# A change to a kernel

A Trainium2 kernel in raw Bass. Each change is traced through the code before it is run; then its result is given, and at the end why.

## The inputs

The reference program's inputs, by name, type and shape:

~~~text
x: float32 [16, 512, 256]
ctx_512: float32 [16, 1601, 128]
g_xattn: float32 [1]
g_ffn: float32 [1]
L0_xattn_Wk: float32 [256, 256]
L0_xattn_bk: float32 [256]
L0_xattn_Wq: float32 [256, 256]
L0_xattn_bq: float32 [256]
L0_xattn_Wv: float32 [256, 256]
L0_xattn_bv: float32 [256]
L0_xattn_Wck: float32 [128, 256]
L0_xattn_bck: float32 [256]
L0_xattn_Wcq: float32 [256, 256]
L0_xattn_bcq: float32 [256]
L0_xattn_Wcv: float32 [128, 256]
L0_xattn_bcv: float32 [256]
L0_xattn_Wp: float32 [256, 256]
L0_xattn_bp: float32 [256]
L0_ffn_Wg: float32 [256, 32]
L0_ffn_W1: float32 [32, 256, 128]
L0_ffn_W2: float32 [32, 128, 256]
L0_ffn_W3: float32 [32, 256, 128]
L0_ffn_Ws1: float32 [256, 256]
L0_ffn_Ws2: float32 [256, 256]
L0_ffn_Ws3: float32 [256, 256]
~~~

## The kernel

This version passes the check below. Parts that the changes do not touch are left out, as marked.

~~~python
from contextlib import ExitStack
import numpy as np
import concourse.bass as bass
from concourse import mybir
F32 = mybir.dt.float32
BF16 = mybir.dt.bfloat16
I32 = mybir.dt.int32
U32 = mybir.dt.uint32
ALU = mybir.AluOpType
ACT = mybir.ActivationFunctionType
AX = mybir.AxisListType
PARTS = "PFMLX"
class Event:
    def __init__(self, sem, by=1, **events):
        self.sem, self.by = sem, by
# ... lines 16 to 18 left out
        self.kind, self.b, self.loops = kind, b, loops
        self.starts = {}
        self.first, self.last = kind == "F", kind == "L"
# ... lines 22 to 38 left out
class Engine:
# ... lines 40 to 42 left out
    def wait_ge(self, ev, part, i, alone=False):
        key = (ev, part)
        if self.seen.get(key, -(10**9)) >= i:
            return
        self.seen[key] = i
        value = part.start(ev) + i * ev.by
        if isinstance(value, int) and value <= 0:
            return
        assert isinstance(value, int) or (ev.n["P"] + ev.n["F"] + i) > 0
        self.e.wait_ge(ev.sem, value)
        if (self.alone or alone) and not isinstance(value, int):
            self.e.sem_inc(self.spare, 1)
# ... lines 55 to 63 left out
T, C, TC, CC, H, D = 512, 256, 1601, 128, 16, 16
NQ, KC = T // 128, C // 128
NCT = (TC + 127) // 128
REST = TC - 128 * (NCT - 1)
VE = D + 1
VW = 8 * VE
E, K = 32, 4
# ... lines 71 to 77 stand in the diff
    ch, r = divmod(n, SLOTS // 2)
    v, r = divmod(r, NCT + NQ)
    return (ch, v, "cross", r) if r < NCT else (ch, v, "self", r - NCT)
def shape_of(kind, kt):
    if kind == "cross":
# ... lines 83 to 93 stand in the diff
def stack_items(g):
    return [("stack", g, kind) for kind in PIECES]
def value_items(ch):
    return [("value", ch, 4 * i, min(4, NCT - 4 * i)) for i in range(4)] + [("value", ch, NCT, NQ)]
FINISH = ([("xr",), ("bias",)] + [("outproj", q) for q in range(NQ)] + [("norm2",)] + [("trans", "xn2", kc) for kc in range(KC)]
          + [("router",)] + [("hidden", m) for m in range(KC)] + [("shared", q) for q in range(NQ)])
# ... lines 100 to 112 stand in the diff
                + max_items(0)[0] + [("whole", 0), ("shift", 0)] + split_items(1)]
    if kind == "X":
        f = FINISH
        return [[x] for x in f[:2] + [("spread",), ("experts", 3)] + f[2:10] + ROUTE + [("bounds",), ("fill", 0), ("table",)] + f[10:12]
                + [("fill", 1)] + f[12:] + SCATTER]
    out, load = [[] for _ in range(2 * HALF)], [0.0] * (2 * HALF)
    def deal(at, places, items, cost):
        for n, it in zip(places, items, strict=True):
# ... lines 121 to 132 stand in the diff
            due += level - load[n]
            while i < len(items) and (due >= costs[i] / 2 or n == hi - 1):
                out[n].append(items[i])
                due -= costs[i]
# ... lines 137 to 157 stand in the diff
    if more:
        deal(0, (84, 88, 92), stack_items(0), 0.0)
        deal(0, (118, 122, 126), stack_items(1), 0.0)
    at = 0
    for q in range(1, 5 if more else 4):
# ... lines 163 to 170 stand in the diff
    def __init__(self, kind):
        self.kind, self.items = kind, plan(kind)
        self.bank, self.turn, self.number, self.uses = {}, {}, {}, [0] * RB
        n = 0
        for here in self.items:
            for it in here:
                for i in range(BANKS.get(it[0], 0)):
                    self.bank[it, i], self.turn[it, i], self.number[it, i] = n % RB, self.uses[n % RB] + 1, n + 1
                    self.uses[n % RB] += 1
                    n += 1
        self.entries = n
PLANS = {kind: Plan(kind) for kind in PARTS}
# ... lines 183 to 189 stand in the diff
        def sb(name, shape, dt=F32):
            return ctx.enter_context(nc.sbuf_tensor(name, shape, dt))
        wq = sb("wq", [128, KC, C])
        wk = sb("wk", [128, KC, C])
        wv = sb("wv", [128, KC, C])
# ... lines 195 to 201 left out
        ws2 = sb("ws2", [128, KC, C])
        bcol = sb("bcol", [128, 4, 2])
        bvb = sb("bvb", [128, C])
        bcvb = sb("bcvb", [128, C])
# ... lines 206 to 215 stand in the diff
        SW = T + TC - 2 * 512 + 1
        split = [sb(f"split{i}", [128, 3 * SW], BF16) for i in range(2)]
        rest = sb("rest", [128, 2, 512])
        prob = sb("prob", [128, 2, 4, 512])
        xa = sb("xa", [128, NQ, C])
        xt = sb("xt", [128, KC, T])
        ct = sb("ct", [128, TC])
        yg = sb("yg", [128, 2, T])
        oc = sb("oc", [128, 2, T])
        num = sb("num", [128, 2, T])
        den = sb("den", [128, 2, T])
# ... lines 227 to 233 left out
        pmx = sb("pmx", [128, 4, NQ, 4])
        mc = [sb(f"mc{i}", [128, 32]) for i in range(2)]
        mr = sb("mr", [32, 2, 128], BF16)
        ps = ctx.enter_context(nc.psum_tensor("scores", [128, SB, 512], F32))
        pm = ctx.enter_context(nc.psum_tensor("ring", [128, RB, 512], F32))
        po = ctx.enter_context(nc.psum_tensor("outs", [128, 512], F32))
# ... lines 240 to 248 left out
        ones = sb("ones", [128, 128], BF16)
# ... lines 250 to 273 left out
        def event(name, by=1, **n):
            return Event(ctx.enter_context(nc.semaphore(f"s_{name}")), by, **n)
        def each(n):
            return dict(F=n, M=n, L=n)
        scored = event("scored", **each(4 * SLOTS))
        summed = event("summed", **each(SLOTS))
        ring = event("ring", **{k: p.entries for k, p in PLANS.items()})
        freed = [event(f"freed{k}", **{kind: p.uses[k] for kind, p in PLANS.items()}) for k in range(RB)]
        exped = event("exped", **each(4 * SLOTS))
# ... lines 283 to 291 left out
        guess = event("guess", P=1, F=1, M=2, L=1, X=1)
        ln1 = event("ln1", P=4, F=4, M=4)
        xn2 = event("xn2", M=4, L=4, X=4)
        inverse = event("inverse", **each(4))
# ... lines 296 to 302 stand in the diff
        blanked = event("blanked", X=4)
        low = event("low", P=14, F=14, M=14)
        newton = event("newton", P=16, F=16, M=32, L=16, X=16)
        biased = event("biased", M=4, L=4, X=4)
# ... lines 307 to 312 left out
        loaded = event("loaded", 16, P=LOADS)
        x_in = event("x_in", 16, P=1, F=1, M=1)
        ctx_in = event("ctx_in", 16, P=1, F=1, M=1)
        xr_in = event("xr_in", 16, M=1, L=1, X=1)
# ... lines 317 to 325 stand in the diff
        zeroed = event("zeroed", 16, M=1, L=1, X=1)
        walled = event("walled", 16, L=30, X=10)
        filled = event("filled", 16, X=E + 1)
        tab_in = event("tab_in", 16, X=2 * NC2)
# ... lines 330 to 333 left out
        def full(eng, part, it, i=0):
            eng.wait_ge(ring, part, PLANS[part.kind].number[it, i])
        def read(eng, part, it, i=0, **how):
            p = PLANS[part.kind]
            eng.wait_ge(freed[p.bank[it, i]], part, p.turn[it, i], **how)
        def bank_of(part, it, i=0):
            return PLANS[part.kind].bank[it, i]
        def free_of(part, it, i=0):
            return freed[bank_of(part, it, i)].sem
# ... lines 343 to 354 left out
        def fill(eng, rows):
# ... lines 356 to 362 left out
        row_no = lambda g: min(g, 1)
        stats_no = lambda part, which: 1 if which == "x1" or part.kind in "PF" else 2
        def pe_program(eng):
            pe = Engine(eng, spare["pe"])
            def take(part, it, i=0):
                k, turn = PLANS[part.kind].bank[it, i], PLANS[part.kind].turn[it, i]
                pe.wait_ge(freed[k], part, turn - 1)
                return pm[:, k, :]
            def scores(part, n, pair):
                ch, v, kind, kt = slot_of(n)
# ... lines 373 to 386 stand in the diff
                last = kt == (NCT if kind == "cross" else NQ) - 1
                if kind == "cross":
                    pe.wait_ge(exped, part, 4 * n + 4)
                else:
# ... lines 391 to 393 left out
                if n == 0:
                    for k in range(RB):
                        pe.wait_ge(freed[k], part, 0)
                if n == SLOTS // 2:
                    for it in value_items(1):
                        read(pe, part, it)
                for j in range(4):
                    hl = 4 * v + j
                    mm = eng.matmul(po[32 * j:32 * j + 32, q0:T], vt[ch][0:m, VW * vi + VE * hl:VW * vi + VE * hl + 32],
                                    prob[0:m, n % 2, j, q0:T], start=kt == 0, stop=last)
                    if j == 3:
                        mm.then_inc(summed.sem, 1)
            def item(part, it):
                what = it[0]
                if what == "trans":
                    src, kc = it[1], it[2]
                    dst = take(part, it)
                    pe.wait_ge(ln1 if src == "ln1" else xn2, part, 4)
                    for q in range(NQ):
                        mm = eng.transpose(dst[:, 128 * q:128 * q + 128], xa[:, q, 128 * kc:128 * kc + 128], ident[:, :])
                        if q == NQ - 1:
                            mm.then_inc(ring.sem, 1)
                elif what == "split":
                    ch, kind = it[1], it[2]
                    i, wt_, n0, n, at, piece, no = split_of(ch, kind)
                    dst = take(part, it)
                    cs = slice(128 * ch, 128 * ch + 128)
                    if i == 3:
                        pe.wait_ge(ctx_in, part, 1)
                        eng.matmul(dst[:, 0:n], wck[:, cs], ct[:, n0:n0 + n], start=True, stop=True).then_inc(ring.sem, 1)
                    else:
                        for kc in range(KC):
                            read(pe, part, ("trans", "ln1", kc))
                        for kc in range(KC):
                            mm = eng.matmul(dst[:, 0:n], wt_[:, kc, cs], xt[:, kc, :], start=kc == 0, stop=kc == KC - 1)
                            if kc == KC - 1:
                                mm.then_inc(ring.sem, 1)
                elif what == "value":
                    ch, k0, nk = it[1:]
                    dst = take(part, it)
                    cs = slice(128 * ch, 128 * ch + 128)
                    if k0 >= NCT:
# ... lines 436 to 438 left out
                        for q in range(NQ):
                            for kc in range(KC):
                                mm = eng.matmul(dst[:, 128 * q:128 * q + 128], xt[:, kc, 128 * q:128 * q + 128], wv[:, kc, cs],
                                                start=kc == 0, stop=kc == KC - 1)
                                if q == NQ - 1 and kc == KC - 1:
                                    mm.then_inc(ring.sem, 1)
                    else:
                        pe.wait_ge(ctx_in, part, 1 if part.kind == "P" or ch == 0 else 0)
                        for i in range(nk):
                            r0 = 128 * (k0 + i)
                            n = min(128, TC - r0)
                            mm = eng.matmul(dst[0:n, 128 * i:128 * i + 128], ct[:, r0:r0 + n], wcv[:, cs], start=True, stop=True)
# ... lines 451 to 477 stand in the diff
                    pe.wait_ge(whole, part, shift_no(part, g), alone=True)
                    eng.transpose(dst[0:32, 0:128], mc[g % 2][:, :], ident[:, :]).then_inc(ring.sem, 1)
                elif what == "outproj":
                    q = it[1]
                    dst = take(part, it)
                    pe.wait_ge(mixed, part, 0)
                    for ch in range(2):
                        mm = eng.matmul(dst[:, 0:C], yg[:, ch, 128 * q:128 * q + 128], wp[:, ch, :], start=ch == 0, stop=ch == 1)
                        if ch == 1:
                            mm.then_inc(ring.sem, 1)
                elif what == "router":
                    dst = take(part, it)
                    for kc in range(KC):
                        read(pe, part, ("trans", "xn2", kc))
                    for q in range(NQ):
                        for kc in range(KC):
                            mm = eng.matmul(dst[:, E * q:E * q + E], xt[:, kc, 128 * q:128 * q + 128], wg[:, kc, :],
                                            start=kc == 0, stop=kc == KC - 1)
                            if q == NQ - 1 and kc == KC - 1:
                                mm.then_inc(ring.sem, 1)
                elif what == "hidden":
                    m = it[1]
                    for i, wt_ in ((0, ws1), (1, ws3)):
                        dst = take(part, it, i)
                        for kc in range(KC):
                            mm = eng.matmul(dst, wt_[:, kc, 128 * m:128 * m + 128], xt[:, kc, :], start=kc == 0, stop=kc == KC - 1)
                            if kc == KC - 1:
                                mm.then_inc(ring.sem, 1)
                elif what == "shared":
                    q = it[1]
                    dst = take(part, it)
                    for m in range(KC):
                        read(pe, part, ("hidden", m), 1)
                    for m in range(KC):
                        mm = eng.matmul(dst[:, 0:C], gates_of(part)[0][:, m, 128 * q:128 * q + 128], ws2[:, m, :], start=m == 0, stop=m == KC - 1)
                        if m == KC - 1:
                            mm.then_inc(ring.sem, 1)
                elif what == "spread":
                    for i in range(2):
                        dst = take(part, it, i)
                        pe.wait_ge(copied, part, 0)
                        eng.matmul(dst[64:128, :], sel[:, :], oc[:, i, :], start=True, stop=True).then_inc(ring.sem, 1)
                elif what == "table":
                    dst = take(part, it)
                    pe.wait_ge(tabled, part, 29)
                    eng.transpose(dst[0:2 * NC2, 0:128], tab.rearrange("p k c -> p (k c)"), ident[:, :]).then_inc(ring.sem, 1)
                elif what == "rank":
                    dst = take(part, it)
                    pe.wait_ge(routed, part, 30)
                    for q in range(NQ + 1):
                        for p in range(min(q, NQ - 1) + 1):
                            mm = eng.matmul(dst[:, E * q:E * q + E], (tri if p == q else ones)[:, :], mem[:, E * p:E * p + E],
                                            start=p == 0, stop=p == min(q, NQ - 1))
                            if q == NQ and p == NQ - 1:
                                mm.then_inc(ring.sem, 1)
            def run(part):
                items = PLANS[part.kind].items
                if part.kind in "PX":
                    for here in items:
                        for it in here:
                            item(part, it)
                    return
                for n in range(SLOTS):
                    for pair in range(2):
                        scores(part, n, pair)
                        for it in items[2 * n + pair]:
                            item(part, it)
                    if n or not part.first:
                        weighted(part, n - 1)
            start = Part("P", 0, B - 2)
            pe.wait_ge(loaded, start, LOADS)
            pe.wait_ge(consts, start, CONSTS)
            pe.wait_ge(setup, start, 4)
            run(start)
            pe.wait_ge(oned, start, 8)
            run(Part("F", 0, B - 2))
            for b in range(1, B - 1):
                run(Part("M", b, B - 2))
            run(Part("L", B - 1, B - 2))
            left = Part("X", B - 1, B - 2)
            weighted(left, -1)
            run(left)
        def act_program(eng):
            act = Engine(eng, spare["act"])
            held = {}
            def exps(part, n, pair):
                ch, v, kind, kt = slot_of(n)
                m, q0, _, _ = shape_of(kind, kt)
                for p in range(2):
                    i, j = 4 * n + 2 * pair + p, 2 * pair + p
                    act.wait_ge(scored, part, i + 1)
                    act.wait_ge(summed, part, n - 1)
                    eng.activation(prob[0:m, n % 2, j, q0:T], ps[0:m, i % SB, q0:T], ACT.Exp, scale=SCALE).then_inc(exped.sem, 1)
# ... lines 571 to 578 left out
            def item(part, it):
                what = it[0]
                if what == "trans":
                    src, kc = it[1], it[2]
# ... lines 583 to 585 left out
                    elif part.kind == "X":
                        act.wait_ge(ring, part, 0)
                    elif part.kind != "P":
                        full(act, part, value_items(1)[4])
                    eng.copy(xt[:, kc, :], pm[:, bank_of(part, it), :]).then_inc(free_of(part, it), 1)
# ... lines 591 to 602 left out
                elif what == "shift":
                    g = it[1]
                    full(act, part, it)
                    if part.kind != "P":
                        act.wait_ge(rowed[(g - 1) % 4], part, row_no((g - 1) % 4))
                    eng.activation(mr[:, 0, :], pm[0:32, bank_of(part, it), 0:128], ACT.Copy, scale=-1.0).then_inc(row0.sem, 1)
                elif what == "hidden":
# ... lines 610 to 618 left out
                    eng.activation(gates_of(part)[1][:, 0, :], pm[:, bank_of(part, it), :], ACT.Tanh, scale=0.5).then_inc(tanhed.sem, 1)
# ... lines 620 to 629 left out
            def run(part):
                items = PLANS[part.kind].items
                if part.kind in "PX":
                    for here in items:
                        for it in here:
                            item(part, it)
                    return
                for n in range(SLOTS):
                    for pair in range(2):
                        exps(part, n, pair)
                        for it in items[2 * n + pair]:
                            item(part, it)
                    if n or not part.first:
                        outs(part, n - 1)
# ... lines 644 to 654 stand in the diff
            act.wait_ge(setup, start, 4)
            run(start)
            run(Part("F", 0, B - 2))
            for b in range(1, B - 1):
# ... lines 659 to 663 left out
        def dve_program(eng):
            dve = Engine(eng, spare["dve"])
            def row_stats(part, src, which):
                at = 9 * (stats_no(part, which) - 1)
                for q in range(NQ):
                    eng.bn_stats(stat[:, q, :], src[:, q, :]).then_inc(ln.sem, 1)
# ... lines 670 to 678 left out
            def normalise(part, src, which, done):
                dve.wait_ge(newton, part, 16 * stats_no(part, which))
                for q in range(NQ):
                    eng.tensor_scalar(xa[:, q, :], src[:, q, :], mv[:, q, 0:1], rstd[:, q:q + 1], ALU.subtract, ALU.mult
                                      ).then_inc(done.sem, 1)
# ... lines 684 to 686 left out
            def step(part, no, op):
                dve.wait_ge(routed, part, no - 1)
                op().then_inc(routed.sem, 1)
            def tables(part):
                done = [0]
                def then(op):
                    op.then_inc(tabled.sem, 1)
                    done[0] += 1
                    dve.wait_ge(tabled, part, done[0])
# ... lines 696 to 709 left out
                last = a[:, E - 1:E]
# ... lines 711 to 724 left out
            def item(part, it):
                what = it[0]
                if what == "stats1":
                    dve.wait_ge(x_in, part, 1)
                    row_stats(part, xa, "x")
                elif what == "norm1":
                    normalise(part, xa, "x", ln1)
                elif what == "norm2":
# ... lines 733 to 752 stand in the diff
                    full(dve, part, it)
                    eng.tensor_copy(lgt[:, :, :], pm[:, bank_of(part, it), 0:E * NQ].rearrange("p (q e) -> p q e", e=E)
                                    ).then_inc(free_of(part, it), 1)
                elif what == "soft_a":
                    read(dve, part, ("router",))
# ... lines 758 to 761 left out
                    step(part, 1, lambda: eng.tensor_reduce(tot[:, 0:NQ], lgt[:, :, :], AX.X, ALU.max))
                    step(part, 2, lambda: eng.tensor_tensor(v3(sm), lgt[:, :, :], by_q(tot[:, 0:NQ]), ALU.subtract))
# ... lines 764 to 790 left out
                elif what == "spread":
                    for i in range(2):
                        full(dve, part, it, i)
                        eng.reciprocal(den[64:128, i, :], pm[64:128, bank_of(part, it, i), :]).then_inc(free_of(part, it, i), 1)
# ... lines 795 to 801 left out
                elif what == "table":
                    tables(part)
                    full(dve, part, it)
                    eng.tensor_copy(tabt[0:2 * NC2, :], pm[0:2 * NC2, bank_of(part, it), 0:128]).then_inc(free_of(part, it), 1)
                elif what == "rank":
                    full(dve, part, it)
                    src = pm[:, bank_of(part, it), :]
                    step(part, 31, lambda: eng.tensor_tensor(v3(place), v3(src[:, 0:E * NQ]), by_e(cnt[:, :]), ALU.add))
                    dve.wait_ge(routed, part, 31)
                    eng.tensor_tensor(cnt[:, :], cnt[:, :], src[:, E * NQ:E * NQ + E], ALU.add).then_inc(free_of(part, it), 1)
# ... lines 812 to 825 left out
            def second(part, it):
                what = it[0]
                if what == "split":
# ... lines 829 to 833 left out
                    eng.scalar_tensor_tensor(out=rest[:, no % 2, 0:n], in0=pm[:, bank_of(part, it), 0:n], scalar=bcol[:, i, ch:ch + 1],
                                             in1=first, op0=ALU.add, op1=ALU.subtract).then_inc(free_of(part, it), 1)
                    read(dve, part, it)
                    eng.tensor_copy(mid, rest[:, no % 2, 0:n]).then_inc(middle.sem, 1)
# ... lines 838 to 841 left out
                elif what == "value":
                    ch, k0, nk = it[1:]
# ... lines 844 to 847 left out
                    src = pm[0:n, bank_of(part, it), :]
# ... lines 849 to 882 left out
            def run(part):
                items = PLANS[part.kind].items
# ... lines 885 to 918 left out
        def pool_program(eng):
# ... lines 920 to 932 left out
            def mask(part, n):
                ch, v, kind, kt = slot_of(n)
                if kind == "self":
                    q0 = 128 * kt
                    pool.wait_ge(exped, part, 4 * n + 4)
                    eng.affine_select(out=prob[:, n % 2, :, q0:q0 + 128], in_=prob[:, n % 2, :, q0:q0 + 128],
                                      compare_op=ALU.is_ge, fill=0.0, base=0, pattern=[[0, 4], [1, 128]],
                                      channel_multiplier=-1).then_inc(masked.sem, 1)
            def sums(part, n):
# ... lines 942 to 951 left out
                for j in range(4):
                    eng.dma_start(num[64 * v + D * j:64 * v + D * j + D, :, :], oc[32 * j:32 * j + D, :, :]).then_inc(packed.sem, 16)
            def inverses_out(part, g):
                pool.wait_ge(inverse, part, g + 1)
                pool.wait_ge(spread, part, g)
                eng.dma_start(scr["inverses"].rearrange("j (r c) -> (j r) c", c=32), dsum[:, :]).then_inc(inv_out.sem, 16)
            def inverses_in(part, g):
# ... lines 959 to 961 left out
                eng.dma_start(den[64 * v:64 * v + 64, :, :].rearrange("p a n -> p (a n)"),
                              scr["inverses"].unsqueeze(1).broadcast_to([4, D, 2 * T])).then_inc(spread.sem, 16)
# ... lines 964 to 990 left out
            def second(part, it):
                what = it[0]
                if what == "split":
                    ch, kind = it[1], it[2]
                    i, wt_, n0, n, at, piece, no = split_of(ch, kind)
                    mid, last = (split[piece % 2][:, r * SW + at:r * SW + at + n] for r in (1, 2))
                    pool.wait_ge(middle, part, no + 1)
                    eng.tensor_tensor(last, rest[:, no % 2, 0:n], mid, ALU.subtract).then_inc(low.sem, 1)
                elif what == "outproj" and it[1] == NQ - 1:
                    inverse_root(part, "x1")
            def run(part):
                items = PLANS[part.kind].items
# ... lines 1003 to 1009 left out
                for n in range(SLOTS):
# ... lines 1011 to 1019 left out
                    for pair in range(2):
                        if pair == 1:
# ... lines 1022 to 1024 left out
                        left = items[2 * n + pair]
                        for it in left:
                            item(part, it)
                    if n or not part.first:
                        sums(part, n - 1)
# ... lines 1030 to 1045 stand in the diff
            eng.memset(cnt[:, :], 0.0).then_inc(consts.sem, 1)
            eng.iota(down[:, :], pattern=[[-1, E]], base=E, channel_multiplier=0,
                     allow_small_or_imprecise_dtypes=True).then_inc(consts.sem, 1)
            eng.iota(over[:, :], pattern=[[128, K * NQ]], base=dump, channel_multiplier=1,
                     allow_small_or_imprecise_dtypes=True).then_inc(consts.sem, 1)
            eng.iota(token[:, :], pattern=[[128, NQ]], base=0, channel_multiplier=1,
                     allow_small_or_imprecise_dtypes=True).then_inc(consts.sem, 1)
            eng.memset(zero[:, :], 0.0).then_inc(consts.sem, 1)
            eng.tensor_copy(sel[:, :].rearrange("p (j d) -> p j d", d=D),
                            ident[:, :].rearrange("p (j c) -> p j c", c=32)[:, :, D:D + 1].broadcast_to([128, 4, D])
                            ).then_inc(consts.sem, 1)
            pool.wait_ge(consts, start, CONSTS)
            pool.wait_ge(loaded, start, LOADS)
# ... lines 1059 to 1075 left out
        def sp_program(eng):
            sp = Engine(eng, spare["sp"], alone=True)
            def item(part, it):
                what = it[0]
                if what == "load_x":
# ... lines 1081 to 1083 left out
                    else:
                        sp.wait_ge(ring, part, 0)
                    eng.dma_start(xa[:, :, :], x[next_of(part)].rearrange("(q p) c -> p q c", p=128)).then_inc(x_in.sem, 16)
                elif what == "load_ctx":
                    if part.kind != "P":
                        full(sp, part, value_items(1)[3])
                    if part.fin:
                        sp.wait_ge(x1_out, part, 1)
                    eng.dma_start(ct[:, :], ctx_t[next_of(part)][:, 0:TC]).then_inc(ctx_in.sem, 16)
                elif what == "stack":
                    g, kind = it[1:]
                    ch, v = divmod(g, 2)
                    dst, parts, done, c0 = {"q": (qst, QP, stacked, 0), "ck0": (kst, KP, stacked, 0),
                                            "ck3": (kst, KP, stacked_rest, 2 * T)}[kind]
                    cn = cut_cols[kind]
                    if part.kind != "P":
# ... lines 1100 to 1109 stand in the diff
                    else:
                        full(sp, part, value_items(1)[3])
                    sp.wait_ge(x1_out, part, 0)
                    eng.dma_start(xr[:, :, :], x[fin_of(part)].rearrange("(q p) c -> p q c", p=128)).then_inc(xr_in.sem, 16)
                elif what == "norm2":
                    sp.wait_ge(xn2, part, 4)
                    eng.dma_start(tiles(scr["xn"], fin_of(part)), xa[:, :, :]).then_inc(xn_out.sem, 16)
                elif what == "fetch":
# ... lines 1118 to 1124 left out
                    eng.dma_start(xs3[:, :, 0:C], tiles(scr["xn"], fin_of(part))).then_inc(xs_in.sem, 16)
                elif what == "experts":
                    i = it[1]
                    sp.wait_ge(scored, part, 4 * (NCT + NQ) * (i + 1) if part.kind == "L" else 0)
                    for lo, hi in PLACES[i]:
# ... lines 1130 to 1136 left out
                        eng.dma_start(wall[:, lo:hi, at:at + C], w["W2"][lo:hi].rearrange("e p c -> p e c")).then_inc(walled.sem, 16)
# ... lines 1138 to 1152 left out
            def second(part, it):
                what = it[0]
                if what == "split" and it[2] in PIECES:
                    ch, kind = it[1], it[2]
                    i, wt_, n0, n, at, piece, no = split_of(ch, kind)
                    cn = cut_cols[kind]
                    sp.wait_ge(low, part, no + 1)
                    if part.kind != "P":
                        for g in range(2 * ch, 2 * ch + 2):
                            sp.wait_ge((stacked_rest if kind == "ck3" else stacked)[g], part, ch)
                    eng.dma_start(scr["parts"][ch, PIECES.index(kind)][:, :, 0:cn].rearrange("k p c -> p k c"),
                                  split[piece % 2][:, :].rearrange("p (k c) -> p k c", k=3)[:, :, 0:cn]
                                  ).then_inc(wrote[piece % 2].sem, 16)
                elif what == "shift":
                    g = it[1]
                    read(sp, part, it)
# ... lines 1169 to 1176 stand in the diff
                    eng.dma_start(tiles(scr["sums0"], fin_of(part)), xr[:, :, :]).then_inc(x1_out.sem, 16)
            def run(part):
                items = PLANS[part.kind].items
                left = []
                for here in items:
                    if part.kind in "PX":
                        for it in here:
# ... lines 1184 to 1196 left out
            for dst, src in ((wq, w["Wq"]), (wk, w["Wk"]), (wv, w["Wv"]), (wcq, w["Wcq"]),
                             (ws1, w["Ws1"]), (ws3, w["Ws3"]), (ws2, w["Ws2"]), (wg, w["Wg"]), (wp, w["Wp"])):
                eng.dma_start(dst[:, :, :], src.rearrange("(k p) n -> p k n", p=128)).then_inc(loaded.sem, 16)
# ... lines 1200 to 1209 left out
            sp.wait_ge(loaded, start, LOADS)
            sp.wait_ge(consts, start, CONSTS)
# ... lines 1212 to 1227 left out
def build_experts(nc, B, scr, wall, table):
    E, C, H, KC, GR = 32, 256, 128, 2, 256
# ... lines 1230 to 1233 left out
    with ExitStack() as ctx:
        def sb(name, shape, dt=F32):
            return ctx.enter_context(nc.sbuf_tensor(name, shape, dt))
        we = [sb(f"e_we{i}", [128, 2 * KC * H + C]) for i in range(UW)]
        ident = sb("e_ident", [128, 128])
# ... lines 1239 to 1249 left out
        py = [ctx.enter_context(nc.psum_tensor(f"e_py{i}", [128, 2, C], F32)) for i in range(2)]
        def event(name, by=1, **n):
            return Event(ctx.enter_context(nc.semaphore(f"e_{name}")), by, **n)
        four = dict(F=U, M=U, X=U)
        consts = event("consts", F=2)
# ... lines 1255 to 1268 left out
        def parts(eng, run):
# ... lines 1270 to 1273 left out
        def pe_program(eng):
# ... lines 1275 to 1284 left out
            def hidden(part, g):
# ... lines 1286 to 1289 left out
                for m in range(2):
                    for kc in range(KC):
                        c0 = H * (KC * m + kc)
# ... lines 1293 to 1461 left out
def build(nc, arrays, out):
    x, ctx_t = arrays["x"], arrays["ctx_t"]
    B, T, C = x.shape
    w = {k.split("_")[-1]: a for k, a in arrays.items() if k.startswith("L0_")}
    w["g_xattn"], w["g_ffn"] = arrays["g_xattn"], arrays["g_ffn"]
    E = w["Wg"].shape[1]
# ... lines 1468 to 1470 left out
    scr = {
# ... lines 1472 to 1478 left out
    with ExitStack() as ctx:
        TC, W = ctx_t.shape[2], 4 * 128 + C
        stacks = ctx.enter_context(nc.sbuf_tensor("stacks", [128, 2 * 8 * (3 * T + TC + 1)], BF16))
# ... lines 1482 to 1486 left out
def kernel(**inputs):
# ... lines 1488 to 1491 left out
    for name, value in inputs.items():
        value = np.asarray(value)
        if name == "ctx_512":
            name, value = "ctx_t", value.transpose(0, 2, 1)
# ... lines 1496 to 1503 left out
~~~

## The check

Each version is built for the chip and then run in the instruction-level simulator with its race detector on. The run must end, and the outputs must be finite and agree with the reference within bounds. A version can fail by a data race, a semaphore race, a deadlock, NaN or inf, wrong values, a read of memory that it has not written, or a refusal by the build. The simulator fills memory that was never written with NaN and refuses most reads of bytes that still belong to an earlier tile. The race detector takes semaphore waits and drains, with what follows from them, as order. Queue order serves between TensorE's matmuls and transposes, except in the row-tile case below; on another engine it does not order a compute instruction's write after an earlier compute instruction's read, whatever the distance. It also counts as data races, when nothing orders them, two engines on one PSUM bank and 32-partition quadrant, reads included; two matmuls from different row tiles of one tiling mode into one bank and quadrant; and two Pool instructions in which different Q7 cores both read or both write the same 16 partitions, the cores being counted from each operand's start partition. A wait on an engine's compute instruction covers its earlier compute instructions. Most reads of SBUF or PSUM bytes last written under another tensor's name are refused, padding included.

## Change 1, to the kernel above

~~~diff
--- before.py
+++ after.py
@@ -71,7 +71,7 @@
 SLOTS = 2 * 2 * (NCT + NQ)
 HALF = SLOTS
 RB, SB = 4, 3
-LOADS, CONSTS = 9 + 2 + 4 + 3 + 2, 14
+LOADS, CONSTS = 9 + 2 + 4 + 3 + 2, 19
 KINDS = ("cq", "q", "k", "ck0", "ck1", "ck2", "ck3")
 PIECES = ("q", "ck0", "ck3")
 def slot_of(n):
@@ -83,11 +83,11 @@
         return (128 if kt < NCT - 1 else REST), 0, kt, T + 128 * kt
     return 128, 128 * kt, NCT + kt, 128 * kt
 def max_items(g):
-    out = [("own", g, j, qt) for j in range(4) for qt in range(NQ)]
-    costs = [0.35 + 0.18 * qt for j in range(4) for qt in range(NQ)]
-    for j in range(4):
-        out += [("cross", g, j, qt, part) for qt in range(NQ) for part in range(3)] + [("rest", g, j)]
-        costs += [0.82] * (3 * NQ) + [0.46]
+    out = [("own", g, pair, qt) for pair in range(2) for qt in range(NQ)]
+    costs = [0.7 + 0.3 * qt for pair in range(2) for qt in range(NQ)]
+    for pair in range(2):
+        out += [("cross", g, pair, qt, part) for qt in range(NQ) for part in range(3)] + [("rest", g, pair)]
+        costs += [1.2] * (3 * NQ) + [0.8]
     return out, costs
 def split_items(ch):
     return [("split", ch, kind) for kind in KINDS]
@@ -100,13 +100,7 @@
 ROUTE = ([("fetch",), ("soft_a",), ("soft_b",)] + [(f, k) for k in range(K) for f in ("choose_a", "choose_b")]
          + [("rank",), ("pick",), ("rows_a",), ("rows_b",)])
 SCATTER = [("scatter", q, k) for q in range(NQ) for k in range(K)]
-DEFERRED = ("split", "value", "shift", "outproj", "hidden", "shared")
-MAXIMA = {
-    0: (5, 4, 1, 1, 4, 0, 1, 3, 2, 1, 3, 2, 4, 2, 2, 3, 2, 3, 2, 3, 2, 3, 3, 3, 3, 2, 2, 2),
-    28: (3, 2, 2, 1, 5, 5, 2, 3, 2, 1, 2, 1, 3, 2, 2, 2, 3, 2, 0, 2, 1, 0, 1, 3, 1, 4, 2, 1, 2, 1, 4, 0, 2, 1),
-    62: (3, 1, 2, 3, 3, 3, 3, 2, 2, 2, 3, 1, 3, 1, 4, 2, 1, 2, 1, 3, 1, 1, 1, 1, 1, 0, 3, 3, 2, 4, 0, 1, 3, 2),
-    96: (1, 3, 4, 1, 2, 3, 2, 3, 1, 4, 2, 3, 0, 3, 2, 3, 2, 3, 2, 1, 2, 2, 0, 1, 2, 2, 2, 4, 0, 1, 2, 1, 2, 2),
-}
+WHOLE_ARRAY = ("trans", "split", "value", "shift", "outproj", "router", "hidden", "shared", "rank")
 def plan(kind):
     if kind == "P":
         return [[x] for x in [("trans", "ln1", kc) for kc in range(KC)] + split_items(0) + stack_items(0) + stack_items(1) + value_items(0)
@@ -121,12 +115,6 @@
             out[at + n].append(it)
             load[at + n] += cost
     def fill(lo, hi, items, costs):
-        if kind == "M":
-            for n, k in zip(range(lo, hi), MAXIMA[lo]):
-                out[n] += items[:k]
-                items = items[k:]
-            assert not items
-            return
         level = (sum(costs) + sum(load[lo:hi])) / (hi - lo)
         i, due = 0, 0.0
         for n in range(lo, hi):
@@ -137,21 +125,21 @@
                 i += 1
     fin, more = kind in "ML", kind in "FM"
     quad, early = HALF // 2, 6
-    deal(0, (2, 3, 5, 7, 9), value_items(1), 1.35)
+    deal(0, (3, 5, 7, 9, 11), value_items(1), 1.35)
     deal(0, (12, 16, 20), stack_items(2), 0.0)
     deal(0, (50, 54, 58), stack_items(3), 0.0)
     if fin:
-        deal(0, (8, 24, 28, 29, 30, 31, 37, 39, 40, 41), FINISH[:10], 0.9)
-        deal(0, (43, 46), FINISH[10:12], 2.9)
-        deal(0, (49, 50, 51, 52), FINISH[12:], 0.8)
+        deal(0, (8, 24, 27, 27, 31, 31, 37, 39, 39, 41), FINISH[:10], 0.9)
+        deal(0, (43, 45), FINISH[10:12], 2.9)
+        deal(0, (49, 49, 51, 51), FINISH[12:], 0.8)
     if more:
-        deal(0, (42, 54, 47, 53, 55, 56), [("load_x",), ("load_ctx",), ("stats1",), ("norm1",)]
+        deal(0, (42, 54, 47, 53, 55, 55), [("load_x",), ("load_ctx",), ("stats1",), ("norm1",)]
              + [("trans", "ln1", kc) for kc in range(KC)], 0.5)
-        deal(0, (57, 60, 63, 66, 69, 72, 75), split_items(0), 1.8)
-        deal(HALF, range(24, 41, 4), value_items(0), 1.35)
-        deal(HALF, range(47, 66, 3), split_items(1), 1.8)
+        deal(0, (57, 61, 63, 67, 69, 73, 75), split_items(0), 1.8)
+        deal(HALF, range(25, 42, 4), value_items(0), 1.35)
+        deal(HALF, (47, 51, 53, 57, 59, 63, 65), split_items(1), 1.8)
     if fin:
-        deal(HALF, (9, 10, 11, 12, 13, 14, 15, 16, 17, 18, 19, 22, 23, 24, 25), ROUTE, 1.0)
+        deal(HALF, (9, 10, 11, 12, 13, 14, 15, 16, 17, 18, 19, 21, 23, 24, 25), ROUTE, 1.0)
         deal(HALF, range(28, 28 + len(SCATTER)), SCATTER, 0.0)
     if kind == "L":
         deal(0, (36, 70, 104), [("experts", i) for i in range(3)], 0.0)
@@ -163,8 +151,10 @@
         fill(at, quad * q - early, *max_items(q % 4))
         at = quad * q - early
         deal(at, (0, 1), [("whole", q % 4), ("shift", q % 4)], 0.3)
-    return [sorted(here, key=lambda it: it[0] in DEFERRED) for here in out]
-BANKS = {"trans": 1, "split": 1, "value": 1, "own": 1, "cross": 1, "rest": 1, "shift": 1, "outproj": 1, "router": 1,
+    for n, here in enumerate(out):
+        assert n % 2 or not any(it[0] in WHOLE_ARRAY for it in here)
+    return [sorted(here, key=lambda it: it[0] in WHOLE_ARRAY) for here in out]
+BANKS = {"trans": 1, "split": 1, "value": 1, "own": 2, "cross": 2, "rest": 2, "shift": 1, "outproj": 1, "router": 1,
          "hidden": 2, "shared": 1, "rank": 1, "spread": 2, "table": 1}
 PLACES = (((0, 2), (11, 16)), ((2, 5), (16, 21)), ((5, 8), (21, 27)), ((8, 11), (27, 32)))
 class Plan:
@@ -183,7 +173,9 @@
 def build_attention(nc, B, x, ctx_t, w, scr, stacks, wall, table):
     tokens, cap, stride, groups, dump = limits(B)
     QP, KP = (0, 0, 1, 1, 0, 2), (0, 1, 0, 1, 2, 0)
-    KR = D * len(QP)
+    STEPS = ((0, 4), (4, 6))
+    PR = D * STEPS[0][1]
+    SR = D * (STEPS[1][1] - STEPS[1][0])
     SCALE = 1.0 / float(np.sqrt(D))
     EPS = 1e-5
     with ExitStack() as ctx:
@@ -206,10 +198,10 @@
         bpt = sb("bpt", [128, C])
         gates = sb("gates", [128, 2])
         ident = sb("ident", [128, 128])
-        identb = sb("identb", [128, 128], BF16)
+        identb = sb("identb", [128, 192], BF16)
         maskb = sb("maskb", [128, 128], BF16)
         QW, KW = 4 * 2 * T, 4 * (T + TC + 1)
-        cut = lambda at, n: stacks[:, at:at + n].rearrange("p (h c) -> p h c", h=4)
+        cut = lambda at, n: [stacks[:, at + i * n // 2:at + (i + 1) * n // 2].rearrange("p (h c) -> p h c", h=2) for i in range(2)]
         qst = [cut(QW * g, QW) for g in range(4)]
         kst = [cut(4 * QW + KW * g, KW) for g in range(4)]
         vt = [sb(f"vt{c}", [128, (NCT + NQ) * VW + 16]) for c in range(2)]
@@ -296,7 +288,7 @@
         routed = event("routed", M=40, L=40, X=40)
         tagged = event("tagged", M=2, L=2, X=2)
         setup = event("setup", P=4)
-        oned = event("oned", 16, P=8)
+        oned = event("oned", 16, P=16)
         tabled = event("tabled", X=29)
         consts = event("consts", P=CONSTS)
         masked = event("masked", **each(16))
@@ -317,9 +309,9 @@
         wrote = [event(f"wrote{i}", 16, P=3, F=3, M=3) for i in range(2)]
         loads = [dict(P=1, F=1, M=1), dict(P=1, F=1, M=1), dict(F=1, M=1, L=1), dict(F=1, M=1, L=1)]
         shifts = [dict(P=1, F=1, M=1)] + 3 * [dict(F=1, M=1, L=1)]
-        stacked = [event(f"stacked{g}", 12 * 16, **loads[g]) for g in range(4)]
-        stacked_rest = [event(f"stacked_rest{g}", 6 * 16, **loads[g]) for g in range(4)]
-        rowed = [event(f"rowed{g}", 32, **shifts[g]) for g in range(4)]
+        stacked = [event(f"stacked{g}", 24 * 16, **loads[g]) for g in range(4)]
+        stacked_rest = [event(f"stacked_rest{g}", 12 * 16, **loads[g]) for g in range(4)]
+        rowed = [event(f"rowed{g}", 64, **shifts[g]) for g in range(4)]
         xn_out = event("xn_out", 16, M=1, L=1, X=1)
         x1_out = event("x1_out", 16, M=1, L=1, X=1)
         xs_in = event("xs_in", 16, M=1, L=1, X=1)
@@ -373,14 +365,18 @@
                 m, q0, _, k0 = shape_of(kind, kt)
                 qc = 0 if kind == "cross" else T
                 g = 2 * ch + v
-                for p in range(2):
-                    j, i = 2 * pair + p, 4 * n + 2 * pair + p
-                    k = i % SB
-                    before = i - SB if i >= SB else max(j for j in range(4 * SLOTS) if j % SB == k) - 4 * SLOTS
-                    pe.wait_ge(exped, part, before + 1)
-                    pe.wait_ge(rowed[g], part, row_no(g))
-                    eng.matmul(ps[0:m, k, q0:T], kst[g][0:KR + 2, j, k0:k0 + m],
-                               qst[g][0:KR + 2, j, qc + q0:qc + T], start=True, stop=True).then_inc(scored.sem, 1)
+                for step in range(2):
+                    for side in range(2):
+                        i = 4 * n + 2 * pair + side
+                        k = i % SB
+                        before = i - SB if i >= SB else max(j for j in range(4 * SLOTS) if j % SB == k) - 4 * SLOTS
+                        pe.wait_ge(exped, part, before + 1)
+                        pe.wait_ge(rowed[g], part, row_no(g))
+                        on = slice(64 * side, 64 * side + (SR + 2 if step else PR))
+                        mm = eng.matmul(ps[0:m, k, q0:T], kst[g][step][on, pair, k0:k0 + m],
+                                        qst[g][step][on, pair, qc + q0:qc + T], start=step == 0, stop=step == 1)
+                        if step:
+                            mm.then_inc(scored.sem, 1)
             def weighted(part, n):
                 ch, v, kind, kt = slot_of(n % SLOTS)
                 m, q0, vi, _ = shape_of(kind, kt)
@@ -451,27 +447,40 @@
                             if i == nk - 1:
                                 mm.then_inc(ring.sem, 1)
                 elif what == "cross":
-                    g, j, qt, of = it[1:]
-                    dst = take(part, it)
+                    g, pair, qt, of = it[1:]
                     pe.wait_ge(stacked_rest[g], part, load_no(part, g))
-                    eng.matmul(dst, qst[g][0:KR, j, 128 * qt:128 * qt + 128],
-                               kst[g][0:KR, j, T + 512 * of:T + 512 * of + 512], start=True, stop=True).then_inc(ring.sem, 1)
+                    for side in range(2):
+                        dst = take(part, it, side)
+                        on = slice(64 * side, 64 * side + PR)
+                        eng.matmul(dst, qst[g][0][on, pair, 128 * qt:128 * qt + 128],
+                                   kst[g][0][on, pair, T + 512 * of:T + 512 * of + 512], start=True, stop=True).then_inc(ring.sem, 1)
                 elif what == "rest":
-                    g, j = it[1:]
-                    dst = take(part, it)
+                    g, pair = it[1:]
                     pe.wait_ge(stacked_rest[g], part, load_no(part, g))
+                    dsts = [take(part, it, side) for side in range(2)]
                     for qt in range(NQ):
-                        mm = eng.matmul(dst[:, 66 * qt:66 * qt + 66], qst[g][0:KR, j, 128 * qt:128 * qt + 128],
-                                        kst[g][0:KR, j, T + TC - 66:T + TC], start=True, stop=True)
-                        if qt == NQ - 1:
-                            mm.then_inc(ring.sem, 1)
+                        for side in range(2):
+                            on = slice(64 * side, 64 * side + PR)
+                            mm = eng.matmul(dsts[side][:, 66 * qt:66 * qt + 66], qst[g][0][on, pair, 128 * qt:128 * qt + 128],
+                                            kst[g][0][on, pair, T + TC - 66:T + TC], start=True, stop=True)
+                            if qt == NQ - 1:
+                                mm.then_inc(ring.sem, 1)
                 elif what == "own":
-                    g, j, qt = it[1:]
+                    g, pair, qt = it[1:]
                     n = 128 * (qt + 1)
-                    dst = take(part, it)
                     pe.wait_ge(stacked[g], part, load_no(part, g))
-                    eng.matmul(dst[:, 0:n], qst[g][0:KR, j, T + 128 * qt:T + n], kst[g][0:KR, j, 0:n], start=True, stop=False)
-                    eng.matmul(dst[:, 128 * qt:n], identb[:, :], maskb[:, :], start=False, stop=True).then_inc(ring.sem, 1)
+                    dsts = [take(part, it, side) for side in range(2)]
+                    for side in range(2):
+                        on = slice(64 * side, 64 * side + PR)
+                        eng.matmul(dsts[side][:, 0:n], qst[g][0][on, pair, T + 128 * qt:T + n], kst[g][0][on, pair, 0:n],
+                                   start=True, stop=False)
+                    for half in range(2):
+                        for side in range(2):
+                            on = slice(64 * side, 64 * side + 64)
+                            mm = eng.matmul(dsts[side][:, n - 128 + 64 * half:n], identb[on, 64 - 64 * half:192 - 64 * half], maskb[on, 0:128 - 64 * half],
+                                            start=False, stop=half == 1)
+                            if half:
+                                mm.then_inc(ring.sem, 1)
                 elif what == "shift":
                     g = it[1]
                     dst = take(part, it)
@@ -644,11 +653,12 @@
             start = Part("P", 0, B - 2)
             act.wait_ge(consts, start, CONSTS)
             for g in range(4):
-                flat = kst[g][KR:KR + 2, :, :].rearrange("p h c -> p (h c)")
-                n = KW // 128 * 128
-                eng.dma_start(flat[:, 0:n].rearrange("p (a c) -> p a c", c=128),
-                              ones[0:2, :].unsqueeze(1).broadcast_to([2, n // 128, 128])).then_inc(oned.sem, 16)
-                eng.dma_start(flat[:, n:KW], ones[0:2, 0:KW - n]).then_inc(oned.sem, 16)
+                for side in range(2):
+                    flat = kst[g][1][64 * side + SR:64 * side + SR + 2, :, :].rearrange("p h c -> p (h c)")
+                    n = KW // 2 // 128 * 128
+                    eng.dma_start(flat[:, 0:n].rearrange("p (a c) -> p a c", c=128),
+                                  ones[0:2, :].unsqueeze(1).broadcast_to([2, n // 128, 128])).then_inc(oned.sem, 16)
+                    eng.dma_start(flat[:, n:KW // 2], ones[0:2, 0:KW // 2 - n]).then_inc(oned.sem, 16)
             act.wait_ge(loaded, start, LOADS)
             eng.activation(gates[:, :], gates[:, :], ACT.Tanh).then_inc(gated.sem, 1)
             act.wait_ge(consts, start, CONSTS)
@@ -733,20 +743,22 @@
                     dve.wait_ge(ring, part, 0)
                     normalise(part, xr, "x1", xn2)
                 elif what in ("cross", "rest", "own"):
-                    g, j = it[1:3]
-                    full(dve, part, it)
-                    src = pm[:, bank_of(part, it), :]
-                    if what == "cross":
-                        dst = pmx[:, j, it[3], it[4]:it[4] + 1]
-                    elif what == "rest":
-                        dst, src = pmx[:, j, :, 3], src[:, 0:66 * NQ].rearrange("p (q n) -> p q n", q=NQ)
-                    else:
-                        dst, src = mc[g % 2][:, 8 * j + 4 + it[3]:8 * j + 5 + it[3]], src[:, 0:128 * (it[3] + 1)]
-                    eng.tensor_reduce(dst, src, AX.X, ALU.max).then_inc(free_of(part, it), 1)
+                    g, pair = it[1:3]
+                    for side in range(2):
+                        full(dve, part, it, side)
+                        src, at = pm[:, bank_of(part, it, side), :], 2 * side + pair
+                        if what == "cross":
+                            dst = pmx[:, at, it[3], it[4]:it[4] + 1]
+                        elif what == "rest":
+                            dst, src = pmx[:, at, :, 3], src[:, 0:66 * NQ].rearrange("p (q n) -> p q n", q=NQ)
+                        else:
+                            dst, src = mc[g % 2][:, 8 * at + 4 + it[3]:8 * at + 5 + it[3]], src[:, 0:128 * (it[3] + 1)]
+                        eng.tensor_reduce(dst, src, AX.X, ALU.max).then_inc(free_of(part, it, side), 1)
                 elif what == "whole":
                     g = it[1]
                     for last in max_items(g)[0][-RB:]:
-                        read(dve, part, last)
+                        for side in range(2):
+                            read(dve, part, last, side)
                     eng.tensor_reduce(mc[g % 2][:, :].rearrange("p (h a q) -> p h a q", a=2, q=NQ)[:, :, 0, :], pmx[:, :, :, :],
                                       AX.X, ALU.max).then_inc(whole.sem, 1)
                 elif what == "router":
@@ -1030,16 +1042,22 @@
             start = Part("P", 0, B - 2)
             item(start, ("stats1",))
             eng.memset(ident[:, :], 0.0).then_inc(consts.sem, 1)
-            eng.memset(maskb[:, :], 0.0).then_inc(consts.sem, 1)
+            eng.memset(ones[:, :], 0.0).then_inc(consts.sem, 1)
+            eng.memset(identb[:, :], 0.0).then_inc(consts.sem, 1)
+            eng.memset(maskb[:, :], -1e30).then_inc(consts.sem, 1)
             pool.wait_ge(consts, start, 2)
             eng.affine_select(out=ident[:, :], in_=ident[:, :], compare_op=ALU.not_equal, fill=1.0, base=0,
                               pattern=[[-1, 128]], channel_multiplier=1).then_inc(consts.sem, 1)
-            eng.affine_select(out=maskb[:, :], in_=maskb[:, :], compare_op=ALU.is_ge, fill=-1e30, base=0,
+            eng.affine_select(out=ones[:, :], in_=ones[:, :], compare_op=ALU.is_ge, fill=-1e30, base=0,
                               pattern=[[-1, 128]], channel_multiplier=1).then_inc(consts.sem, 1)
-            pool.wait_ge(consts, start, 3)
-            eng.tensor_copy(identb[:, :], ident[:, :]).then_inc(consts.sem, 1)
+            pool.wait_ge(consts, start, 6)
+            for side in range(2):
+                on = slice(64 * side, 64 * side + 64)
+                eng.tensor_copy(identb[on, 64:128], ident[on, on]).then_inc(consts.sem, 1)
+                eng.tensor_copy(maskb[on, 0:64], ones[on, on]).then_inc(consts.sem, 1)
+            pool.wait_ge(consts, start, 10)
             eng.memset(tri[:, :], 1.0).then_inc(consts.sem, 1)
-            pool.wait_ge(consts, start, 6)
+            pool.wait_ge(consts, start, 11)
             eng.affine_select(out=tri[:, :], in_=tri[:, :], compare_op=ALU.is_gt, fill=0.0, base=0,
                               pattern=[[1, 128]], channel_multiplier=-1).then_inc(consts.sem, 1)
             eng.memset(ones[:, :], 1.0).then_inc(consts.sem, 1)
@@ -1100,10 +1118,13 @@
                         sp.wait_ge(scored, part, 4 * (NCT + NQ) * (g + 1) if ch == 0 else 0)
                     i = 1 if kind == "ck0" else 0
                     sp.wait_ge(wrote[i], part, 0 if ch else 2 if kind == "ck3" else 1)
-                    for r, src in enumerate(parts):
-                        eng.dma_start(dst[g][D * r:D * r + D, :, c0:c0 + cn],
-                                      scr["parts"][ch, PIECES.index(kind), src][64 * v:64 * v + 64, 0:cn].rearrange(
-                                          "(h d) c -> d h c", d=D)).then_inc(done[g].sem, 16)
+                    for step, (lo, hi) in enumerate(STEPS):
+                        for r in range(lo, hi):
+                            src = scr["parts"][ch, PIECES.index(kind), parts[r]][64 * v:64 * v + 64, 0:cn].rearrange(
+                                "(p s d) c -> s d p c", p=2, s=2)
+                            for side in range(2):
+                                at = 64 * side + D * (r - lo)
+                                eng.dma_start(dst[g][step][at:at + D, :, c0:c0 + cn], src[side]).then_inc(done[g].sem, 16)
                 elif what == "xr":
                     if part.kind == "X":
                         sp.wait_ge(ring, part, 0)
@@ -1169,8 +1190,10 @@
                     if part.kind != "P":
                         sp.wait_ge(scored, part, 4 * (NCT + NQ) if g == 0 else 0)
                     for i in range(2):
-                        eng.dma_start(qst[g][KR + i:KR + i + 1, :, :].rearrange("o t c -> o (t c)"), mr[:, i, :]
-                                      ).then_inc(rowed[g].sem, 16)
+                        for side in range(2):
+                            at = 64 * side + SR + i
+                            eng.dma_start(qst[g][1][at:at + 1, :, :].rearrange("o t c -> o (t c)"), mr[16 * side:16 * side + 16, i, :]
+                                          ).then_inc(rowed[g].sem, 16)
                 elif what == "shared" and it[1] == NQ - 1:
                     for q in range(NQ):
                         read(sp, part, ("shared", q))
~~~

### Trace

1. Hunks in order.
- `CONSTS` goes 14 to 19.
- `max_items` becomes pairs of heads with new costs.
- `DEFERRED` and `MAXIMA` go; `WHOLE_ARRAY` arrives.
- The M branch of `fill` goes; places are re-dealt.
- An assertion and a new sort are added; `own`, `cross`, `rest` take 2 ring banks.
- `KR` becomes `STEPS`, `PR`, `SR`; `identb` grows to 192 columns; `cut` returns two views.
- `oned` goes P=8 to P=16; `stacked`, `stacked_rest`, `rowed` double.
- Scores run in two steps on two row tiles.
- `cross`, `rest`, `own` run on two row tiles.
- The Activation queue's ones DMAs double.
- VectorE's maxima loop over sides; `whole` reads both sides.
- Pool constants are rebuilt.
- SP's stack and row DMAs split by side.

2. Plan. TC=1601 gives NCT=13, SLOTS=68, 136 places. The assertion `n % 2 or not any(...)` wants whole-array items on odd places. Values are at 3,5,7,9,11; outproj 27,27,31,31; trans 39,39; router 41; hidden 43,45; shared 49,49,51,51; trans ln1 55,55; splits 57 to 75, all odd. With 68 added, 25..41 step 4 and 47..65 stay odd, and `rank`, the twelfth ROUTE item, lands on 68+21=89. `shift` lands on 34q-6+1, odd: 29, 63, 97, 131. The assertion holds, and `fill` drains at `n == hi - 1`.

3. `CONSTS`. Pool increments: ident 1, ones 2, identb 3, maskb 4, two selects 5 and 6, four copies 7 to 10, tri 11, select 12, ones 13, cnt 14, down 15, over 16, token 17, zero 18, sel 19. This matches. Does the side-1 copy at partition 64, taken by cores 0 to 3, clash with the full memset, where cores 4 to 7 own those partitions? `pool.wait_ge(consts, start, 6)` covers both memsets and both selects. `pool.wait_ge(consts, start, 10)` stands before `ones` is rewritten and before `sel` reads all of `ident`. Closed.

4. Mask arithmetic. `identb[on, 64:128]` holds a 64-row identity, with zeros elsewhere. Half 0 takes stationary 64:192, so output rows 0..63 receive `maskb[on, 0:128]`: triangle, then -1e30. Half 1 takes 0:128, so rows 64..127 receive the triangle on the last 64 columns (n-64:n). `maskb[on, 0:64]` comes from the diagonal block `ones[on, on]`, with -1e30 where column exceeds partition. Widths are 128 against 128 and 64 against 64. The mask is right.

5. Stack layout. `STEPS` gives PR=64, SR=32. Each `kst[g][i]` is [128, 2, 2114], each `qst[g][i]` [128, 2, 1024]. `"(p s d) c -> s d p c"` makes head 2·pair+side. Scores write i = 4n+2·pair+side, and `exps` uses j = 2·pair+p: the same head. Maxima go to at = 2·side+pair, so transposed rows 16·side..16·side+15 hold that side's two pairs, and `mr[16 * side:16 * side + 16, i, :]` is 2048 elements for a 2048-element row. DMA counts: q and ck0 are 6·2 each, 24 in all; ck3 12; rows 2·2=4, which is 64. All three agree with the events.

6. Row tiles and PSUM. The Trainium skill's PSUM page says different row tiles may not use one bank at once. First pair: sides 0 and 1 take banks 0 and 1; second pair: banks 2 and 0. Bank 0 moves from row tile 0 to row tile 64. For i=3, before=0, and `pe.wait_ge(exped, part, before + 1)` waits for the ACT read that itself waited `scored`. Closed for a middle trip too, where the same wait uses the wrapped `before`; and i and i+1 never share a bank modulo 3. In the ring, the two sides take consecutive entries, hence different banks modulo 4, and `take` waits on `freed` before reuse. `own` keeps each side in one bank with `start=True` first and then accumulates. The 34-row step at partition 64 stays in the same half of the array.

7. `whole` and buffer reuse. The last four items of `max_items` with two sides are eight entries, covering all four banks at their latest turns. Next-group `cross` writes to `pmx` come after eight `own` items, while `shift` sits one place after `whole`; PE waits `whole` before its transpose, and VectorE's `full` on a later ring entry carries that order. Closed.

8. `oned`. The writers now loop four groups and two sides, each with two `.then_inc(oned.sem, 16)`: 4·2·2 = 16 DMAs, final value 256. The event declares P=16. Who waits? PE's line, outside every hunk, is still `pe.wait_ge(oned, start, 8)`. `wait_ge` computes `part.start(ev) + i * ev.by`; in part P with start zero this is 8·16 = 128. Before the change, 8 DMAs made 128 the full count. Now it is half.

9. Can the half count be safe? Issue order puts g=0 and g=1 (four DMAs each) first, but issue order is not completion. The Trainium skill's DMA page says DMAs on one issuing queue do not complete in order, and that when DMAs in flight share a semaphore a partial count can be filled by a later one's increments. All 16 are issued back to back by ACT with no wait between them. So value 128 can be met by different sets of increments, for example by some from group 2's DMAs while a group 0 DMA is unfinished. That is a wait which different increments can meet.

10. Does something else order them? The matmul that reads them is step 1 of `scores`: `kst[g][step][on, pair, k0:k0 + m]` with rows 32,33 or 96,97. Its other waits are `exped` and `rowed[g]`. `rowed` is incremented by SP's DMAs after `shift`, which wait on `mr` and on `scored`; no printed line makes those depend on `oned`. `stacked` concerns rows 0..31 and 64..95. ACT's following lines wait `loaded`, `consts` and `setup`, not `oned`. The left-out lines of ACT's program cannot be judged. On the printed lines, groups 2 and 3 have no full wait, and groups 0 and 1 none that is exact. An unordered read of the ones rows would follow at slot 0.

11. SBUF growth is 128 bytes per partition in `identb`; no concern.

12. Weighing. The plan, constants, masks, layout and bank handling close. The one fault is `pe.wait_ge(oned, start, 8)` against 16 DMAs. The ambiguous wait is met before the first score matmul, so a semaphore race is forecast first; the data race on the ones rows of `kst` is second, as the same fault seen at the reading matmul. It does not depend on the schedule, since all 16 DMAs are unordered among themselves.

Verdict before the run: it fails with a semaphore race (chance of passing: 5 in 100).

### Result

The version failed with a semaphore race.

~~~text
SemaphoreRace: PE (I-309) waits for semaphore $124 s_oned >= 128, which can be met by Activation (I-32492) (incremented it to 16), Activation (I-32493) (incremented it to 32), Activation (I-32494) (incremented it to 48), Activation (I-32495) (incremented it to 64), Activation (I-32496) (incremented it to 80), Activation (I-32497) (incremented it to 96), Activation (I-32498) (incremented it to 112), Activation (I-32499) (incremented it to 128) and also by Activation (I-32500) (incremented it to 144), Activation (I-32501) (incremented it to 160), Activation (I-32502) (incremented it to 176), Activation (I-32503) (incremented it to 192), Activation (I-32504) (incremented it to 208), Activation (I-32505) (incremented it to 224), Activation (I-32506) (incremented it to 240), Activation (I-32507) (incremented it to 256): on hardware the wait may pass after either.
~~~

## Trying a fix

Steps 8 and 9 found it: the message's `s_oned` >= 128 on PE is `pe.wait_ge(oned, start, 8)`, met by Activation I-32492 to I-32499 or by I-32500 to I-32507. Only the full 256 is exact, so the wait has to count 16.

~~~diff
--- before.py
+++ after.py
@@ -559,5 +559,5 @@
             pe.wait_ge(setup, start, 4)
             run(start)
-            pe.wait_ge(oned, start, 8)
+            pe.wait_ge(oned, start, 16)
             run(Part("F", 0, B - 2))
             for b in range(1, B - 1):
~~~

Sixteen increments of 16 make 256, equal to the event's `P=16`, so no further increment is left to meet the wait, and every row of ones lands before the first scores. ACT issues those DMAs without waiting for PE's scores, so no deadlock should arise. The remaining risk is a second fault hidden by the first: the new row tiles, the denser item places or left-out waits. The printed banks and counts close, so a pass is the likelier outcome. Chance of passing: 80 in 100.

The patched version passed the check.

The run confirms that the exact wait ends the semaphore race and that no second fault was behind it for the check; the patched version was not run on a chip. The patch cures the fault: all sixteen DMAs that write ones are now waited for. No part of the change is given up. PE's first scores may no longer overlap any of those DMAs. Each step-1 read needs only its own group's ones rows, but the one semaphore that the groups share vouches for any of them only at its full count.

## Why change 1 failed

The deciding rule is in the message: a wait for a count is refused when different increments, not ordered as follows, can meet it. An increment that the wait did not count, but that could help to meet it in place of a counted one, is safe only if it is ordered after the wait or after the increments that were counted. Activation issues the ones DMAs with no wait between them, so neither order holds here. In the earlier kernel eight DMAs made up the full count, which protected the same line.

A chip could be harmed too (not run). The DMA page says that DMAs on one queue need not complete in order and that a shared semaphore can reach a count before an earlier DMA has landed. Half the full count cannot vouch for all the rows of ones, and no other printed wait covers the rows that the step-1 matmul reads. All of `run(start)` precedes the wait, so a stale read is possible, not certain.

The trace in hindsight. Step 8 decided it, by setting the new number of DMAs against the unchanged wait; step 9 drew the race from it. One slip, in step 10: `rowed` DMAs are said to "wait on `mr` and on `scored`", yet the code has `if part.kind != "P":` before the `scored` wait, so the rows of group 0 loaded in part P have no such wait. The conclusion there stands. Step 8 assumed "start zero" for `part.start`, whose lines are left out; the printed 128 confirms it. Step 10's unordered read of the ones rows is gone in the patched version, whose wait covers every ones DMA. The patched version keeps the plan, constants, mask and layout that steps 2 to 5 recount, and it passed.

To carry over. When a change multiplies the DMAs that increment one semaphore, recount every wait on it, also those outside the diff: a count below the new total no longer says which of the unordered DMAs has landed.
